# A change to a kernel

A Trainium2 kernel in Tile for eight cores. Each change is traced through the code before it is run; then its result is given, and at the end why.

## The inputs

From the reference program:

~~~python
kernel_name = 'mk_adaln_d1_jaxref_r4_1663d6'
~~~

The reference program's inputs, by name, type and shape, before any split over the cores:

~~~text
L0_attn_hidden_states: bfloat16 [2, 2048, 512]
L0_attn_in_proj_w: bfloat16 [2048, 512]
L0_attn_conv_w: bfloat16 [1024, 1, 4]
L0_attn_conv_b: bfloat16 [1024]
L0_attn_x_proj_w: bfloat16 [160, 1024]
L0_attn_dt_proj_w: bfloat16 [1024, 128]
L0_attn_dt_proj_b: bfloat16 [1024]
L0_attn_A_log: bfloat16 [1024, 16]
L0_attn_D: bfloat16 [1024]
L0_attn_out_proj_w: bfloat16 [512, 1024]
L0_ffn_factors: bfloat16 [8, 512, 512]
L0_ffn_bias: bfloat16 [512]
L0_c: bfloat16 [2, 512]
L0_wmod: bfloat16 [512, 3072]
~~~

## The kernel

This version passes the check below. Parts that the changes do not touch are left out, as marked.

~~~python
from contextlib import ExitStack
import numpy as np
import concourse.bass as bass
from concourse import mybir
BF = mybir.dt.bfloat16
F32 = mybir.dt.float32
AF = mybir.ActivationFunctionType
ALU = mybir.AluOpType
GROUPS = [list(range(8))]
W8 = ("core_a", "core_b", "hbm")
P = 128
NST = 16
EPS = 1e-5
NCH = 4
TC = 512
H = 256
NG = NCH * NST
WARM = 5
def input_shard_spec():
    return {
        "L0_attn_hidden_states": ("core_a", None, None),
        "L0_attn_x_proj_w": (None, W8),
        "L0_attn_dt_proj_w": (W8, None),
        "L0_attn_dt_proj_b": (W8,),
        "L0_attn_A_log": (W8, None),
        "L0_attn_D": (W8,),
        "L0_attn_out_proj_w": (None, W8),
        "L0_ffn_factors": (None, W8, None),
        "L0_wmod": (None, W8),
    }
def kernel(tc, ins, outs):
# ... lines 32 to 39 left out
    with ExitStack() as es:
        const = es.enter_context(tc.sbuf_pool(name="const", bufs=1))
        work = es.enter_context(tc.sbuf_pool(name="work", bufs=2))
        small = es.enter_context(tc.sbuf_pool(name="small", bufs=4))
        bcp = es.enter_context(tc.sbuf_pool(name="bcp", bufs=2))
        scp = es.enter_context(tc.sbuf_pool(name="scp", bufs=3))
        psm = es.enter_context(tc.psum_pool(name="psm", bufs=3))
# ... lines 47 to 51 left out
        def exchange(dst, src, **word):
            while open_colls:
                yield
            open_colls.append(1)
            ncoll[0] += 1
            with tc.collective(replica_groups=GROUPS, shared_outs=[dst], sems=1, stream=f"x{ncoll[0] % 4}") as cc:
                yield
                (recv,) = cc.sems
                inc = cc.remote_dma_broadcast_einops(dst, src, remote_sem=recv, **word)
                cc.wait_inc(recv, inc, acquire=[dst])
            open_colls.pop()
        def gather(dst, src, pat="R p f -> S p R f"):
            return exchange(dst, src, repeat=pat)
        def a2a(dst, src, pat="R p S f -> S p R f"):
            return exchange(dst, src, rearrange=pat)
        def run(g):
            for _ in g:
                pass
        zero1 = const.tile([P, 1], F32, name="zero1")
        nc.vector.memset(zero1[:], 0.0)
        warm = const.tile([P, 1], F32, name="warm")
        nc.scalar.activation(warm[:], zero1[:], AF.Silu)
        ones = const.tile([P, P], F32, name="ones")
        nc.gpsimd.memset(ones[:], 1.0)
        ident = const.tile([P, P], BF, name="ident")
        nc.gpsimd.affine_select(out=ident[:], in_=ones[:], pattern=[[1, P]], base=0, channel_multiplier=-1,
                                compare_op=ALU.is_equal, fill=0.0)
        cmod = const.tile([8, P], BF, name="cmod")
        nc.scalar.dma_start(out=cmod[:], in_=ins["L0_c"][:, :].rearrange("b (k p) -> (b k) p", p=P))
        wmod = bcp.tile([P, 4, 384], BF, name="wmod", tag="Ct")
        nc.sync.dma_start(out=wmod[:], in_=ins["L0_wmod"][:, :].rearrange("(k p) n -> p k n", p=P))
        convb = const.tile([8, P], BF, name="convb")
        nc.scalar.dma_start(out=convb[:], in_=ins["L0_attn_conv_b"][:].rearrange("(k p) -> k p", p=P))
        convw = const.tile([P, 8, 4], BF, name="convw")
        nc.scalar.dma_start(out=convw[:], in_=ins["L0_attn_conv_w"][:, :, :].rearrange("(k p) o t -> p k (o t)", p=P))
        winh = [bcp.tile([P, 4, 512], BF, name=f"winh{i}", tag="Bt") for i in range(2)]
        w_in = ins["L0_attn_in_proj_w"]
        def load_wh(i, eng=nc.sync):
            eng.dma_start(out=winh[i // 2][:, 2 * (i % 2):2 * (i % 2) + 2, :],
                              in_=w_in[i * 256:(i + 1) * 256, :].rearrange("(e p) h -> p e h", p=P))
        load_wh(0)
        pid = nc.sync.partition_id()
        q = pid % 4
        win = work.tile([P, 512], BF, name="win", tag="ot", bufs=1)
        xr = [const.tile([P, 512], BF, name=f"xr{c}") for c in range(NCH)]
        def load_x(c):
            nc.sync.dma_start(out=xr[c][:], in_=x[0, bass.ds(q * P + c * TC, P), :])
        xh = const.tile([P, 512], BF, name="xh")
        nc.vector.memset(xh[:], 0.0)
        x4 = x[0].rearrange("(c t) h -> c t h", c=NCH)
        t0 = (q * P + 509) % 512
        load_x(0)
        nc.sync.dma_start(out=xh[0:3, :], in_=x4[0, bass.ds(t0, 3), :])
        nc.sync.dma_start(out=xh[3:12, :], in_=x4[bass.ds((q + 3) // 4, 3), bass.ds(t0, 3), :])
        tab = const.tile([P, 4], F32, name="tab")
        nc.sync.dma_start(out=tab[:], in_=table_dram[bass.ds(pid, 1), :].rearrange("a b -> (a b)").partition_broadcast(P))
        load_x(1)
        load_wh(1)
        load_wh(2)
        wxp0 = const.tile([P, P], BF, name="wxp0")
        nc.sync.dma_start(out=wxp0[:], in_=ins["L0_attn_x_proj_w"][0:P, :])
        wxp1 = const.tile([32, P], BF, name="wxp1")
        nc.sync.dma_start(out=wxp1[:], in_=ins["L0_attn_x_proj_w"][P:160, :])
        nc.sync.dma_start(out=win[:], in_=w_in[bass.ds(pid * P + 1024, P), :])
        dtw = const.tile([P, P], BF, name="dtw")
        nc.sync.dma_start(out=dtw[:], in_=ins["L0_attn_dt_proj_w"][:, :])
        dtb = const.tile([1, P], BF, name="dtb")
        nc.sync.dma_start(out=dtb[:], in_=ins["L0_attn_dt_proj_b"][:].rearrange("(o p) -> o p", o=1))
        alog = const.tile([P, NST], BF, name="alog")
        nc.sync.dma_start(out=alog[:], in_=ins["L0_attn_A_log"][:, :])
        dvec = const.tile([P, 1], BF, name="dvec")
        nc.sync.dma_start(out=dvec[:], in_=ins["L0_attn_D"][:].rearrange("(p o) -> p o", o=1))
        load_x(2)
        load_x(3)
        wout = const.tile([P, 4, P], BF, name="wout")
        nc.sync.dma_start(out=wout[:], in_=ins["L0_attn_out_proj_w"][:, :].rearrange("(k p) e -> p k e", p=P))
        biasr = const.tile([1, 512], BF, name="biasr")
        nc.sync.dma_start(out=biasr[:], in_=ins["L0_ffn_bias"][:].rearrange("(o e) -> o e", o=1))
        epst = const.tile([P, 1], F32, name="epst")
        nc.gpsimd.memset(epst[:], EPS)
        nhalf = const.tile([P, 1], F32, name="nhalf")
        nc.gpsimd.memset(nhalf[:], -0.5)
        onesb = const.tile([16, P], BF, name="onesb")
        S = [const.tile([P, 4, 2, H + 2], BF, name=f"S{g}") for g in range(2)]
        for g in range(2):
            nc.gpsimd.memset(S[g][:, :, :, 0:1], 0.0)
        carry = const.tile([P, NST, 2, 1], BF, name="carry")
        nc.gpsimd.memset(carry[:], 0.0)
        nc.gpsimd.memset(onesb[:], 1.0)
        onesr = const.tile([1, TC], BF, name="onesr")
        nc.gpsimd.memset(onesr[:], 1.0)
        def ln_stats(src, rows, on_pool):
            if isinstance(src, list):
                st = small.tile([P, 2, 6], F32, name="st2", bufs=1)
                for i, s_ in enumerate(src):
                    nc.vector.bn_stats(st[:, i, :], s_)
            else:
                st = small.tile([P, 6], F32, name="st")
                nc.vector.bn_stats(st[:rows], src)
            mvt = small.tile([P, 2], F32, name="mvt")
            nc.vector.bn_aggr(mvt[:rows], st[:rows])
            rs = small.tile([P, 1], F32, name="rs")
            if on_pool:
                ve = small.tile([P, 1], F32, name="ve")
                nc.gpsimd.tensor_tensor(out=ve[:rows], in0=mvt[:rows, 1:2], in1=epst[:rows], op=ALU.add)
                nc.gpsimd.tensor_tensor(out=rs[:rows], in0=ve[:rows], in1=nhalf[:rows], op=ALU.pow)
            else:
                lv = small.tile([P, 1], F32, name="ve")
                nc.scalar.activation(lv[:rows], mvt[:rows, 1:2], AF.Ln, bias=epst[:rows])
                nc.scalar.activation(rs[:rows], lv[:rows], AF.Exp, scale=-0.5)
            return mvt, rs
        def normalize(src, rows, dst, st):
            nc.vector.tensor_scalar(out=dst, in0=src, scalar1=st[0][:rows, 0:1], scalar2=st[1][:rows],
                                    op0=ALU.subtract, op1=ALU.mult)
        WTh = [work.tile([P, 4, 512], BF, name=f"WT0{i}", tag=f"WT0{i}", bufs=1) for i in range(2)]
        WTg = work.tile([P, 8, 512], BF, name="WT1", tag="WT1", bufs=1)
        mods = const.tile([P, 6], F32, name="mods")
        modall = const.tile([P, 8, 6], F32, name="modall")
        gmod = gather(modall[:], mods[:])
        next(gmod)
        def transpose_w(src, pool_, tag):
            tp = pool_.tile([P, 512], BF, name="tpw", tag=tag)
            for k in range(4):
                nc.tensor.transpose(tp[:, k * P:(k + 1) * P], src[:, k * P:(k + 1) * P], ident[:])
            return tp
        def make_wt(e):
            pool_, tag = ((psb, "pb2"), (psb, "pb2"), (psb, "pb2"), (psb, "pb2"), (psy, "yp"), (psm, "mm"), (psb, "pb2"), (psb, "pb2"))[e]
            tp = transpose_w(winh[e // 4][:, e % 4, :], pool_, tag)
            if e == 0:
                nc.vector.tensor_copy(WTh[0][:, e, :], tp[:])
            else:
                nc.scalar.activation(WTh[e // 4][:, e % 4, :], tp[:], AF.Copy)
        def warm_pe(n):
            pw = psm.tile([P, 512], F32, name="pw", tag="mm")
            for _ in range(n):
                nc.tensor.matmul(pw[:], lhsT=ident[:], rhs=xr[0][:], start=True, stop=True)
        ctp = psm.tile([P, 8], BF, name="ctp", tag="mm")
        nc.tensor.transpose(ctp[:], cmod[:], ident[0:8, 0:8])
        csil = const.tile([P, 8], BF, name="csil")
        nc.scalar.activation(csil[:], ctp[:], AF.Silu)
        load_wh(3, nc.scalar)
        cbp = psm.tile([P, 8], BF, name="cbp", tag="mm")
        nc.tensor.transpose(cbp[:], convb[:], ident[0:8, 0:8])
        cbt = const.tile([P, 8], F32, name="cbt")
        nc.vector.tensor_copy(cbt[:], cbp[:])
        modp = psm.tile([P, 3, 2], F32, name="modp", tag="mm")
# ... lines 198 to 205 left out
        convwf = const.tile([P, 32], F32, name="convwf")
        nc.vector.tensor_copy(convwf[:], convw[:].rearrange("p k t -> p (k t)"))
        cdiag = work.tile([P, 32, P], BF, name="cdiag", tag="OR", bufs=1)
        def conv_diag(i):
            nc.gpsimd.affine_select(out=cdiag[:, i:i + 8, :], in_=convwf[:, i:i + 8].unsqueeze(2).to_broadcast([P, 8, P]),
                                    pattern=[[0, 8], [1, P]], base=0, channel_multiplier=-1,
                                    compare_op=ALU.is_equal, fill=0.0)
        xn0 = work.tile([P, 512], BF, name="xn0", bufs=1, tag="xn1")
        mv0 = const.tile([P, 2, 2], F32, name="mv0")
        sts0 = []
        for src in (xh, xr[0]):
            st = small.tile([P, 6], F32, name="st")
# ... lines 218 to 221 left out
        ve0 = const.tile([P, 2], F32, name="ve0")
        nc.gpsimd.tensor_tensor(out=ve0[:], in0=mv0[:, :, 1], in1=epst[:].to_broadcast([P, 2]), op=ALU.add)
        rs0 = const.tile([P, 2], F32, name="rs0")
# ... lines 225 to 230 left out
        st1 = small.tile([P, 6], F32, name="st")
# ... lines 232 to 234 left out
        tx = psm.tile([P, 4, P], BF, name="tx", tag="mm")
        for k in range(4):
            nc.tensor.transpose(tx[:, k, :], xn0[:, k * P:(k + 1) * P], ident[:])
        th = psm.tile([P, 4, 12], BF, name="th", tag="po", bufs=1)
# ... lines 239 to 241 left out
        mtmp = const.tile([P, 24], F32, name="mtmp")
        nc.vector.tensor_scalar(out=mtmp[:], in0=mv3[:, :, 0], scalar1=tab[:, 0:1], scalar2=None, op0=ALU.mult)
        m = const.tile([P, 24], F32, name="m")
        nc.vector.scalar_tensor_tensor(out=m[:], in0=mv3[:, :, 1], scalar=tab[:, 1:2], in1=mtmp[:], op0=ALU.mult, op1=ALU.add)
        ca1 = const.tile([P, 4], F32, name="ca1")
# ... lines 247 to 249 left out
        hTs = {(c,): const.tile([P, 4, 1, w], BF, name=f"hT{c}") for c in range(NCH)}
        def modulate(eng_scalar, dst, src, k):
            if eng_scalar:
                nc.scalar.activation(dst, src, AF.Identity, scale=ca1[:, k:k + 1], bias=sa[:, k:k + 1])
            else:
                nc.vector.tensor_scalar(out=dst, in0=src, scalar1=ca1[:, k:k + 1], scalar2=sa[:, k:k + 1], op0=ALU.mult, op1=ALU.add)
        hal = const.tile([P, 4, 12], F32, name="hal")
        def halo(c):
            nc.vector.tensor_tensor(out=hTs[(c,)][:, :, 0, 0:3], in0=hal[:, :, 3 * c:3 * c + 3], in1=sa.unsqueeze(2).to_broadcast([P, 4, 3]), op=ALU.add)
        h0 = hTs[(0,)]
        for k in range(4):
            modulate(0, h0[:, k, 0, 3:w], tx[:, k, :], k)
        nc.vector.tensor_tensor(out=hal[:], in0=th[:], in1=ca1[:].unsqueeze(2).to_broadcast([P, 4, 12]), op=ALU.mult)
        halo(0)
        nc.vector.tensor_scalar(out=h0[:, :, 0, 0:3], in0=h0[:, :, 0, 0:3], scalar1=tab[:, 2:3], scalar2=None, op0=ALU.mult)
        make_wt(4)
        make_wt(5)
        XPT = const.tile([P, 8, 160], BF, name="XPT")
        xp_my = const.tile([P, 160], BF, name="xp_my")
        tpx = psm.tile([P, 160], BF, name="tpx", tag="po", bufs=1)
        nc.tensor.transpose(tpx[:, 0:P], wxp0[:], ident[:])
        nc.tensor.transpose(tpx[:, P:160], wxp1[:], ident[0:32, 0:32])
        nc.vector.tensor_copy(xp_my[:], tpx[:])
        make_wt(6)
        make_wt(7)
        mv1 = small.tile([P, 2], F32, name="mvt")
        nc.vector.bn_aggr(mv1[:], st1[:])
        UA, GA, DL, BC = [None] * NCH, [None] * NCH, [None] * NCH, [None] * NCH
        def deint(ap):
            return ap.rearrange("p t (j two) -> p t two j", two=2)
        def par_out(ap):
            return ap.rearrange("p t (two j) -> p t two j", two=2)
        def inproj(chs, e, ):
            nt = len(chs)
            pp = psm.tile([P, nt, w], F32, name="ph", tag="mm")
            for k in range(4):
                nc.tensor.matmul(pp[:], lhsT=WTh[e // 4][:, e % 4, k * P:(k + 1) * P], rhs=hTs[chs][:, k, :, :], start=(k == 0), stop=(k == 3))
            return pp
        def evac_h(chs, e, pp, dve):
            hp = work.tile([P, len(chs), w], BF, name=f"hp{len(chs)}", bufs=3)
            if dve:
                nc.vector.tensor_copy(hp[:], pp[:])
            else:
                nc.scalar.activation(hp[:], pp[:], AF.Copy)
            return hp
        def conv(chs, e, hp, pool_, tag):
            pc = pool_.tile([P, len(chs), P], F32, name="pc", tag=tag)
            for t in range(4):
                nc.tensor.matmul(pc[:], lhsT=cdiag[:, e * 4 + t, :], rhs=hp[:, :, t:t + P], start=(t == 0), stop=(t == 3))
            return pc
        def evac_u(u, e, pc, silu):
            nc.scalar.activation(par_out(u[:, e]), deint(pc[:]), AF.Silu if silu else AF.Identity, bias=cbt[:, e:e + 1])
        def send_tile(nt, name):
            return work.tile([P, 8, nt, P], BF, name=name, tag=f"ugs{nt}", bufs=3 - nt)
        def recv_tile(nt, name):
            return const.tile([P, 8, nt, P], BF, name=name)
        step = [-1]
        def short(shape, dt_, name):
            po_free = 0 <= step[0] < 38
            return psm.tile(shape, dt_, name=name, tag="po" if po_free else "mm", bufs=1 if po_free else 3)
        def fl(t):
            return t[:].rearrange("p r t f -> p r (t f)")
        def xproj(chs, u):
            nt = len(chs)
            dl = work.tile([P, nt * P], BF, name="dl", bufs=1)
            bc = work.tile([32, nt * P], BF, name="bc", bufs=1)
            pd = psm.tile([P, nt, P], F32, name="pd", tag="mm")
            for e in range(8):
                nc.tensor.matmul(pd[:], lhsT=XPT[:, e, 0:P], rhs=u[:, e], start=(e == 0), stop=(e == 7))
            pb = psm.tile([32, nt, P], F32, name="pb", tag="mm")
            for e in range(8):
                nc.tensor.matmul(pb[:], lhsT=XPT[:, e, P:160], rhs=u[:, e], start=(e == 0), stop=(e == 7))
            yield
            nc.scalar.activation(dl[:], pd[:].rearrange("p t f -> p (t f)"), AF.Copy)
            nc.scalar.activation(bc[:], pb[:].rearrange("p t f -> p (t f)"), AF.Copy)
            yield dl, bc
        def send_dl_bc(chs, dl, bc):
            nt = len(chs)
            DLt = recv_tile(nt, f"DL{chs[0]}")
            yield from gather(fl(DLt), dl[:])
            for t, c in enumerate(chs):
                DL[c] = DLt[:, :, t, :]
            BCd = nc.dram_tensor(f"BC{chs[0]}", [32, nt * 2, 8, 64], BF)
            yield from gather(BCd[:, :, :, :], bc[:].rearrange("p (t j) -> p t j", j=64), "R p t j -> S p t R j")
            for t, c in enumerate(chs):
                BC[c] = BCd[:, 2 * t:2 * t + 2, :, :].rearrange("n t r j -> n t (r j)")
        def send_u(chs, u):
            Ut = recv_tile(len(chs), f"U{chs[0]}")
            yield from a2a(fl(Ut), fl(u))
            for t, c in enumerate(chs):
                UA[c] = Ut[:, :, t, :]
        def send_g(chs, gt):
            Gt = recv_tile(len(chs), f"G{chs[0]}")
            yield from a2a(fl(Gt), fl(gt))
            for t, c in enumerate(chs):
                GA[c] = Gt[:, :, t, :]
        def front_now(chs, u, px, side):
            pps, pcs = {}, {}
            for e in range(2):
# ... lines 349 to 366 left out
        def ln_late(c, e):
            if e == 0:
                sts[c] = ln_stats(xr[c][:], P, True)
            else:
                xns[c] = work.tile([P, 512], BF, name=f"xn{c}", tag=f"xn{c % 2}", bufs=1)
                normalize(xr[c][:], P, xns[c][:], sts[c])
        txs = {}
        def turn(c):
            txs[c] = psm.tile([P, 4, P], BF, name="tx", tag="mm")
            for k in range(4):
                nc.tensor.transpose(txs[c][:, k, :], xns[c][:, k * P:(k + 1) * P], ident[:])
        def side0(e):
            if e == 0:
                rs1 = small.tile([P, 1], F32, name="rs")
                ve1 = small.tile([P, 1], F32, name="ve")
# ... lines 382 to 392 left out
            if e in (8, 9):
                ln_late(e - 6, 0)
        u0 = send_tile(1, "u0")
        px = psy.tile([P, 2, TC], F32, name="px", tag="yp")
        front_now(c0, u0, px, side0)
        dl0 = work.tile([P, P], BF, name="dl", bufs=1)
        bc0 = work.tile([32, P], BF, name="bc", bufs=1)
        nc.scalar.activation(dl0[:], px[:, 0, 0:P], AF.Copy)
        for i in range(8):
            nc.tensor.matmul(px[0:32, 1, 0:P], lhsT=XPT[:, i, P:160], rhs=u0[:, i], start=(i == 0), stop=(i == 7))
        nc.vector.tensor_copy(bc0[:], px[0:32, 1, 0:P])
        run(send_dl_bc(c0, dl0, bc0))
        run(send_u(c0, u0))
        aneg = const.tile([P, NST], F32, name="aneg")
        tp = psm.tile([P, P], BF, name="tpd", tag="mm")
        nc.tensor.transpose(tp[:], dtw[:], ident[:])
        dtwt = const.tile([P, P], BF, name="dtwt")
        nc.vector.tensor_copy(dtwt[:], tp[:])
        dvf = const.tile([P, 1], F32, name="dvf")
        ddiag = const.tile([P, P], BF, name="ddiag")
        cb1 = m[:, 16:20]
        gvs = {}
        def constants():
            nc.gpsimd.tensor_copy(dvf[:], dvec[:])
            nc.gpsimd.tensor_tensor(out=ddiag[:], in0=ident[:], in1=dvf[:].to_broadcast([P, P]), op=ALU.mult)
            nc.vector.tensor_scalar(out=m[:, 16:20], in0=m[:, 16:20], scalar1=1.0, scalar2=None, op0=ALU.add)
            yield
            sg, ab = {}, {}
            gs = (("ga", m[:, 8:12]), ("gb", m[:, 20:24]))
            for nm, g_ in gs:
                sg[nm] = const.tile([P, 4], F32, name=nm + "s")
                nc.vector.tensor_scalar(out=sg[nm][:], in0=g_, scalar1=0.0, scalar2=2.0, op0=ALU.is_ge, op1=ALU.mult)
                ab[nm] = const.tile([P, 4], F32, name=nm + "a")
                nc.vector.scalar_tensor_tensor(out=ab[nm][:], in0=g_, scalar=-1.0, in1=g_, op0=ALU.mult, op1=ALU.max)
            yield
            for nm, _ in gs:
                nc.vector.tensor_scalar(out=ab[nm][:], in0=ab[nm][:], scalar1=0.25, scalar2=None, op0=ALU.max)
            yield
            for nm, _ in gs:
                gvs[nm] = const.tile([P, 4], F32, name=nm + "v")
                nc.vector.scalar_tensor_tensor(out=gvs[nm][:], in0=sg[nm][:], scalar=-1.0, in1=ab[nm][:], op0=ALU.add, op1=ALU.mult)
            yield
        def pview(ap):
            return ap.rearrange("p r (t j) -> p t r j", t=2)
        chunk = [dict() for _ in range(NCH)]
        def prep(c):
            d = chunk[c]
            while DL[c] is None:
                yield
            DLv = pview(DL[c])
            dt = work.tile([P, 2, TC], F32, name="dt")
            e1 = work.tile([P, 2, TC], F32, name="e1", bufs=1)
            def v_():
                pd = short([P, TC], F32, "pdt")
                nc.tensor.matmul(pd[:], lhsT=dtb[:], rhs=onesr[:], start=True, stop=False)
                nc.tensor.matmul(pd[:], lhsT=dtwt[:], rhs=DLv[:, v_.par], start=False, stop=True)
                return pd
            def plus(par, v):
                nc.vector.scalar_tensor_tensor(out=dt[:, par, :], in0=v[:], scalar=0.0, in1=e1[:, par, :], op0=ALU.max, op1=ALU.add)
            if c == 0:
                vs = []
                for v_.par in range(2):
                    vs.append(v_())
                    nc.scalar.activation(e1[:, v_.par, :], vs[-1][:], AF.Abs)
                yield
                dtu = work.tile([P, 2, TC], BF, name="dtu")
                dts = work.tile([P, TC], F32, name="dts")
                U = pview(UA[c])
                for par in range(2):
                    e1p = e1[:, par, :]
                    nc.scalar.activation(e1p, e1p, AF.Exp, scale=-1.0)
                    nc.scalar.activation(e1p, e1p, AF.Ln, bias=1.0)
                    plus(par, vs[par])
                    nc.vector.tensor_tensor(out=dtu[:, par].rearrange("p (r j) -> p r j", j=64), in0=dt[:, par].rearrange("p (r j) -> p r j", j=64), in1=U[:, par], op=ALU.mult)
                d.update(dt=dt, dts=dts, dtu=dtu, U=U)
                yield
                nc.vector.tensor_tensor(out=dts[:], in0=dt[:, 0, :], in1=dt[:, 1, :], op=ALU.add)
                return
            if True:
                v_.par = 0
                v = v_()
                yield
                nc.scalar.activation(e1[:, 0, :], v[:], AF.Abs)
                v_.par = 1
                v = v_()
                yield
                nc.scalar.activation(e1[:, 1, :], v[:], AF.Abs)
                yield
                nc.scalar.activation(e1[:], e1[:], AF.Exp, scale=-1.0)
                yield
                nc.scalar.activation(e1[:], e1[:], AF.Ln, bias=1.0)
                yield
                v_.par = 0
                v = v_()
                yield
                plus(0, v)
                v_.par = 1
                v = v_()
                yield
                plus(1, v)
                yield
            dts = work.tile([P, TC], F32, name="dts")
            nc.vector.tensor_tensor(out=dts[:], in0=dt[:, 0, :], in1=dt[:, 1, :], op=ALU.add)
            while UA[c] is None:
                yield
            U = pview(UA[c])
            dtu = work.tile([P, 2, TC], BF, name="dtu")
            nc.vector.tensor_tensor(out=dtu[:].rearrange("p t (r j) -> p t r j", j=64), in0=dt[:].rearrange("p t (r j) -> p t r j", j=64), in1=U, op=ALU.mult)
            d.update(dt=dt, dts=dts, dtu=dtu, U=U)
            yield
        gconst = constants()
        def side1(e):
            if e in (1, 2):
                ln_late(e + 1, 1)
            if 3 <= e < 7:
                next(gconst)
            if e == 6:
                next(pg0)
            if e == 7:
                halo(2)
                halo(3)
        u1 = send_tile(1, "u1")
        pg0 = prep(0)
        front_now(c1, u1, None, side1)
        nc.scalar.preload_act_table_set("natural_log_exp_and_others")
        nc.scalar.activation(aneg[:], alog[:], AF.Exp)
        nc.gpsimd.tensor_scalar(out=aneg[:], in0=aneg[:], scalar1=-1.0, scalar2=None, op0=ALU.mult)
        next(pg0)
        xg1 = xproj(c1, u1)
        next(xg1)
        def send_wg():
            tp = transpose_w(win, psm, "mm")
            wt_my = work.tile([P, 512], BF, name="wt_my", tag="xn2", bufs=1)
            nc.scalar.activation(wt_my[:], tp[:], AF.Copy)
            yield
            yield from gather(WTg[:], wt_my[:])
        def prep_q0(c):
            d = chunk[c]
            bs = small.tile([16, TC], BF, name="bs", bufs=1)
            nc.sync.dma_start(out=bs[:], in_=BC[c][0:16, 0, :])
            cs = small.tile([16, TC], BF, name="cs", bufs=1)
# ... lines 534 to 536 left out
            bcm = small.tile([16, TC], BF, name="bcm", bufs=1)
# ... lines 538 to 542 left out
            q0 = work.tile([P, TC], BF, name="q0")
            nc.scalar.activation(q0[:], pq[:], AF.Copy)
            yield
            nc.gpsimd.tensor_tensor(out=q0[:], in0=q0[:], in1=d["dtu"][:, 0, :], op=ALU.mult)
            d["q0"] = q0
            yield
        def silu_run(*tiles):
            for t_ in tiles:
                f = t_[:].rearrange("p e t f -> p (e t f)")
                nc.scalar.activation(f, f, AF.Silu)
            nc.scalar.preload_act_table_set("natural_log_exp_and_others")
        raw = [()]
        def front(chs):
# ... lines 556 to 558 left out
            for k in range(5):
                cur = None
                if k < 4:
                    cur = psm.tile([P, nt, P], BF, name="tph", tag="mm")
# ... lines 563 to 570 left out
            for e in range(10):
                if 1 <= e <= 8:
                    hps[e - 1] = evac_h(chs, e - 1, pps.pop(e - 1), False)
                if e >= 3:
                    evac_u(u, e - 3, pcs.pop(e - 3), False)
                if e < 8:
                    pps[e] = inproj(chs, e)
                if e >= 2:
                    pcs[e - 2] = conv(chs, e - 2, hps.pop(e - 2), psm, "mm")
                yield
            evac_u(u, 7, pcs.pop(7), False)
            yield
            silu_run(u, *raw[0])
            raw[0] = ()
            yield
            yield
            xg = xproj(chs, u)
            next(xg)
            yield
            dl, bc = next(xg)
            yield
            yield from send_dl_bc(chs, dl, bc)
            yield from send_u(chs, u)
        def send1():
            dl, bc = next(xg1)
            yield
            yield from send_dl_bc(c1, dl, bc)
            yield from send_u(c1, u1)
        def gates(chs):
            gt = send_tile(2, f"g{chs[0]}")
            prev = None
            for e in range(9):
                if e > 0:
                    nc.scalar.activation(par_out(gt[:, e - 1]), deint(prev[:]), AF.Copy)
                if e == 8:
                    break
                pp = prev = psm.tile([P, 2, P], F32, name="pg", tag="mm")
                for t, c in enumerate(chs):
                    for k in range(4):
                        nc.tensor.matmul(pp[:, t, :], lhsT=WTg[:, e, k * P:(k + 1) * P], rhs=hTs[(c,)][:, k, 0, 3:w], start=(k == 0), stop=(k == 3))
                yield
            raw[0] = (gt,)
            while raw[0]:
                yield
            yield from send_g(chs, gt)
        wts = {}
        def out_prep():
            tp = short([P, 512], BF, "tpo")
            for k in range(4):
                nc.tensor.transpose(tp[:, k * P:(k + 1) * P], wout[:, k, :], ident[:])
            wo_my = work.tile([P, 512], BF, name="wo_my", tag="xn0", bufs=1)
            nc.scalar.activation(wo_my[:], tp[:], AF.Copy)
            yield
            fac = work.tile([P, 4, 512], BF, name="fac", bufs=1)
            for i in range(2):
                nc.sync.dma_start(out=fac[64 * i:64 * i + 64], in_=ins["L0_ffn_factors"][4 * i:4 * i + 4, :, :].rearrange("r p e -> p r e"))
            id2 = const.tile([P, 64], BF, name="id2")
            nc.gpsimd.tensor_tensor(out=id2[:], in0=ident[:, 0:64], in1=ident[:, 64:P], op=ALU.add)
            WOF = const.tile([P, 12, 512], BF, name="WOF")
            WO, WF = WOF[:, 0:8], WOF[:, 8:12]
            yield from gather(WO, wo_my[:])
            wts.update(WO=WO, WF=WF)
            dgs, rows = {}, {}
            for nm in ("ga", "gb"):
                dgs[nm] = work.tile([P, 4, P], F32, name="dg", bufs=2)
                for k in range(4):
                    nc.gpsimd.tensor_tensor(out=dgs[nm][:, k, :], in0=ident[:], in1=gvs[nm][:, k:k + 1].to_broadcast([P, P]), op=ALU.mult)
                    if k % 2:
                        yield
            pf = short([64, 512], F32, "pf")
            for r in range(4):
                nc.tensor.matmul(pf[:], lhsT=id2[:], rhs=fac[:, r, :], start=(r == 0), stop=(r == 3))
            wf_my = work.tile([64, 512], BF, name="wf_my", tag="xn0", bufs=1)
            nc.scalar.activation(wf_my[:], pf[:], AF.Copy, scale=float(8 ** -0.5))
            yield
            for nm in ("ga", "gb"):
# ... lines 647 to 649 left out
                rows[nm] = work.tile([P, 512], BF, name=nm + "row", bufs=1)
                nc.scalar.activation(rows[nm][:], rp[:], AF.Copy)
                yield
            WFd = nc.dram_tensor("WFd", [8, 64, 512], BF)
# ... lines 654 to 659 left out
            br = const.tile([1, 512], BF, name="br")
# ... lines 661 to 665 left out
        def send_y(c):
            YR = work.tile([P, 8, P], BF, name="YR")
            chunk[c]["YR"] = YR
            yield from a2a(YR[:], chunk[c]["ys"][:])
        late = []
        def out_phase(c):
            YR = chunk[c]["YR"]
            last = c == NCH - 1
            if last:
                pos = [psm.tile([P, H], F32, name=f"po{i}", tag=t_, bufs=n_) for i, (t_, n_) in enumerate((("po", 1), ("mm", 3)))]
            else:
                po = psm.tile([P, 512], F32, name="po", tag="mm" if c == 1 else "po", bufs=3 if c == 1 else 1)
# ... lines 678 to 693 left out
            if not last:
                nm = small.tile([P, 1], F32, name="nm")
# ... lines 696 to 699 left out
            xn2 = [work.tile([P, H], BF, name=f"xn2{i}", bufs=1) for i in range(2)]
# ... lines 701 to 707 left out
            h2 = [work.tile([P, 2, P], BF, name=f"h2{i}", bufs=1) for i in range(2)]
            for i in range(2):
                tp = psm.tile([P, 2, P], BF, name="tp2", tag="mm")
# ... lines 711 to 719 left out
            if not last:
                OR = work.tile([P, 8, 512], BF, name="OR", tag=("OR", "WT1", "OR")[c], bufs=1)
            def store(cols, eng=nc.sync):
                for b in range(2):
                    eng.dma_start(out=out[b, c * TC:(c + 1) * TC, cols].rearrange("(q p) h -> p q h", p=P), in_=OR[:, 4 * b:4 * b + 4, cols])
            def ffn(cols):
                nc.tensor.matmul(po[:, cols], lhsT=onesb[0:1, :], rhs=wts["br"][:, cols], start=False, stop=False, skip_group_check=True)
                for k in range(4):
                    nc.tensor.matmul(po[:, cols], lhsT=h2[k // 2][:, k % 2, :], rhs=wts["WF"][:, k, cols], start=False, stop=(k == 3), skip_group_check=True)
            if not last:
# ... lines 730 to 732 left out
                ot = work.tile([P, 512], BF, name="ot", bufs=1)
# ... lines 734 to 742 left out
            for i in range(2):
                cols = slice(i * H, (i + 1) * H)
                nc.tensor.matmul(pos[i][:], lhsT=onesb[0:1, :], rhs=wts["br"][:, cols], start=False, stop=False, skip_group_check=True)
                for k in range(4):
                    nc.tensor.matmul(pos[i][:], lhsT=h2[k // 2][:, k % 2, :], rhs=wts["WF"][:, k, cols], start=False, stop=(k == 3), skip_group_check=True)
                ots.append(work.tile([P, H], BF, name="oth", bufs=2))
                if i:
                    nc.vector.tensor_copy(ots[i][:], pos[i][:])
                else:
                    nc.scalar.activation(ots[i][:], pos[i][:], AF.Copy)
            ORs = [work.tile([P, 8, H], BF, name=f"OR{i}", tag=f"WT0{i}", bufs=1) for i in range(2)]
            for i in range(2):
                run(gather(ORs[i][:], ots[i][:]))
            for i in range(2):
                for b in range(2):
                    nc.sync.dma_start(out=out[b, c * TC:(c + 1) * TC, i * H:(i + 1) * H].rearrange("(q p) h -> p q h", p=P),
                                      in_=ORs[i][:, 4 * b:4 * b + 4, :])
            yield
        Bts, Cts, As, Bs, Zs, yps = {}, {}, {}, {}, {}, {}
        def load_b(k):
            if 2 * k < NG:
                c, n = divmod(2 * k, NST)
                Bts[k] = bcp.tile([P, 2, 2, TC], BF, name="Bt", tag="Bt")
                nc.sync.dma_start(out=Bts[k][:], in_=BC[c][n:n + 2].partition_broadcast(P))
        def load_c(k):
            if 2 * k < NG:
                c, n = divmod(2 * k, NST)
                Cts[k] = bcp.tile([P, 2, 2, TC], BF, name="Ct", tag="Ct")
                nc.sync.dma_start(out=Cts[k][:], in_=BC[c][16 + n:18 + n].partition_broadcast(P))
        def exps(g):
            if g >= NG:
                return
            c, n = divmod(g, NST)
            d = chunk[c]
            assert "dt" in d, (g, [t[1].__name__ for t in tasks])
            a01 = scp.tile([P, 2, TC], BF, name="a01", bufs=5)
            for t in ([slice(0, 1), slice(1, 2)] if g == 0 else [slice(0, 2)]):
                nc.scalar.activation(a01[:, t], d["dt"][:, t], AF.Exp, scale=aneg[:, n:n + 1])
            a2 = scp.tile([P, TC], F32, name="a2", bufs=4)
            nc.scalar.activation(a2[:], d["dts"][:], AF.Exp, scale=aneg[:, n:n + 1])
            As[g] = (a01, a2)
        def input_b(g):
            if g >= NG:
                return
            c, n = divmod(g, NST)
            b = scp.tile([P, 2, TC], BF, name="b")
            nc.vector.tensor_tensor(out=b[:], in0=chunk[c]["dtu"][:], in1=Bts[g // 2][:, g % 2], op=ALU.mult)
            Bs[g] = b
        def input_p(g):
            if g >= NG:
                return
            b = Bs[g]
            pr = scp.tile([P, TC], BF, name="pr", bufs=2)
            nc.vector.tensor_tensor(out=pr[:], in0=As[g][0][:, 1, :], in1=b[:, 0, :], op=ALU.mult)
            pb2 = psb.tile([P, TC], F32, name="pb2")
            nc.tensor.matmul(pb2[:], lhsT=ident[:], rhs=b[:, 1, :], start=True, stop=False)
            nc.tensor.matmul(pb2[:], lhsT=ident[:], rhs=pr[:], start=False, stop=True)
            Bs[g] = pb2
        def scan(g):
            c, n = divmod(g, NST)
            s = S[n // 4 % 2]
            a2 = As[g][1]
            pb2 = Bs.pop(g)
            for bb in range(2):
                sl = slice(bb * H, (bb + 1) * H)
                nc.vector.tensor_tensor_scan(out=s[:, n % 4, bb, 1:H + 1], data0=a2[:, sl], data1=pb2[:, sl],
                                             initial=s[:, n % 4, bb, 0:1], op0=ALU.mult, op1=ALU.add)
        def outputs(g):
            c, n = divmod(g, NST)
            s = S[n // 4 % 2]
            a01 = As.pop(g)[0]
            z = scp.tile([P, 2, TC], BF, name="z", bufs=4)
            Ct = Cts[g // 2]
# ... lines 816 to 819 left out
            w_ = scp.tile([P, 2, H], BF, name="w")
# ... lines 821 to 829 left out
        def accumulate(g):
# ... lines 831 to 834 left out
            if n == 0:
                yps[c] = psy.tile([P, 2, TC], F32, name="yp")
                for par in range(2):
                    nc.tensor.matmul(yps[c][:, par, :], lhsT=ddiag[:], rhs=d["U"][:, par], start=True, stop=False)
# ... lines 839 to 842 left out
        def finish_y(c):
            ys = work.tile([P, 8, P], BF, name="ys", bufs=1)
            ysv = ys[:].rearrange("p r (j t) -> p t r j", t=2)
            ypv = yps[c][:].rearrange("p t (r j) -> p t r j", j=64)
            if c < NCH - 1:
                nc.vector.tensor_tensor(out=ysv, in0=ypv, in1=pview(GA[c]), op=ALU.mult)
            else:
                for par in (1, 0):
                    nc.vector.tensor_tensor(out=ysv[:, par], in0=ypv[:, par], in1=pview(GA[c])[:, par], op=ALU.mult)
            chunk[c]["ys"] = ys
        LAG = 3
        tasks = []
        TASKS = [
# ... lines 856 to 927 left out
~~~

## The check

Each version is built for the chip and then run in the instruction-level simulator with its race detector on. The run must end, and the outputs must be finite and agree with the reference within bounds. A version can fail by a data race, a semaphore race, a deadlock, NaN or inf, wrong values, a read of memory that it has not written, or a refusal by the build. The simulator fills memory that was never written with NaN and refuses most reads of bytes that still belong to an earlier tile. Tile gives a tile its slot at its first write; tiles of one tag take their slots in the order in which the code first writes them, while other ready work may be reordered; a deadlock over slots is found when the kernel is built.

## Change 1, to the kernel above

~~~diff
--- before.py
+++ after.py
@@ -84,10 +84,10 @@
         nc.scalar.dma_start(out=convb[:], in_=ins["L0_attn_conv_b"][:].rearrange("(k p) -> k p", p=P))
         convw = const.tile([P, 8, 4], BF, name="convw")
         nc.scalar.dma_start(out=convw[:], in_=ins["L0_attn_conv_w"][:, :, :].rearrange("(k p) o t -> p k (o t)", p=P))
-        winh = [bcp.tile([P, 4, 512], BF, name=f"winh{i}", tag="Bt") for i in range(2)]
+        winh = work.tile([P, 8, 512], BF, name="winh", tag="WOF", bufs=1)
         w_in = ins["L0_attn_in_proj_w"]
         def load_wh(i, eng=nc.sync):
-            eng.dma_start(out=winh[i // 2][:, 2 * (i % 2):2 * (i % 2) + 2, :],
+            eng.dma_start(out=winh[:, 2 * i:2 * i + 2, :],
                               in_=w_in[i * 256:(i + 1) * 256, :].rearrange("(e p) h -> p e h", p=P))
         load_wh(0)
         pid = nc.sync.partition_id()
@@ -176,7 +176,7 @@
             return tp
         def make_wt(e):
             pool_, tag = ((psb, "pb2"), (psb, "pb2"), (psb, "pb2"), (psb, "pb2"), (psy, "yp"), (psm, "mm"), (psb, "pb2"), (psb, "pb2"))[e]
-            tp = transpose_w(winh[e // 4][:, e % 4, :], pool_, tag)
+            tp = transpose_w(winh[:, e, :], pool_, tag)
             if e == 0:
                 nc.vector.tensor_copy(WTh[0][:, e, :], tp[:])
             else:
@@ -274,7 +274,7 @@
         make_wt(7)
         mv1 = small.tile([P, 2], F32, name="mvt")
         nc.vector.bn_aggr(mv1[:], st1[:])
-        UA, GA, DL, BC = [None] * NCH, [None] * NCH, [None] * NCH, [None] * NCH
+        UA, GA, DL, BC, BD = [None] * NCH, [None] * NCH, [None] * NCH, [None] * NCH, [None] * NCH
         def deint(ap):
             return ap.rearrange("p t (j two) -> p t two j", two=2)
         def par_out(ap):
@@ -313,16 +313,34 @@
             nt = len(chs)
             dl = work.tile([P, nt * P], BF, name="dl", bufs=1)
             bc = work.tile([32, nt * P], BF, name="bc", bufs=1)
-            pd = psm.tile([P, nt, P], F32, name="pd", tag="mm")
+            pdb = psm.tile([P, 2, P], F32, name="pd", tag="mm")
+            pd = pdb[:, 0:1]
             for e in range(8):
                 nc.tensor.matmul(pd[:], lhsT=XPT[:, e, 0:P], rhs=u[:, e], start=(e == 0), stop=(e == 7))
             pb = psm.tile([32, nt, P], F32, name="pb", tag="mm")
             for e in range(8):
                 nc.tensor.matmul(pb[:], lhsT=XPT[:, e, P:160], rhs=u[:, e], start=(e == 0), stop=(e == 7))
+            bt_mm(pdb[0:64, 1, 0:NST], u)
             yield
             nc.scalar.activation(dl[:], pd[:].rearrange("p t f -> p (t f)"), AF.Copy)
             nc.scalar.activation(bc[:], pb[:].rearrange("p t f -> p (t f)"), AF.Copy)
-            yield dl, bc
+            bd = diag_b(pdb[0:64, 1, 0:NST])
+            yield dl, bc, bd
+        def bt_mm(pb_, u):
+            for e in range(8):
+                nc.tensor.matmul(pb_, lhsT=u[:, e, 0, 64:P], rhs=XPT[:, e, P:P + NST], start=(e == 0), stop=(e == 7))
+        def diag_b(pb_):
+            bt = work.tile([64, NST], F32, name="btok", bufs=1)
+            nc.scalar.activation(bt[:], pb_, AF.Copy)
+            bd = work.tile([64, NST, 64], BF, name="bd", bufs=1)
+            nc.gpsimd.affine_select(out=bd[:], in_=bt[:].unsqueeze(2).to_broadcast([64, NST, 64]),
+                                    pattern=[[0, NST], [1, 64]], base=0, channel_multiplier=-1,
+                                    compare_op=ALU.is_equal, fill=0.0)
+            return bd
+        def send_bd(c, bd):
+            BDd = nc.dram_tensor(f"BD{c}", [8, 64, NST * 64], BF)
+            yield from gather(BDd[:, :, :], bd[:].rearrange("p n j -> p (n j)"), "R p f -> S R p f")
+            BD[c] = BDd[:, :, :].rearrange("(rb r2) p (n j) -> (r2 p) rb n j", r2=2, j=64)
         def send_dl_bc(chs, dl, bc):
             nt = len(chs)
             DLt = recv_tile(nt, f"DL{chs[0]}")
@@ -400,9 +418,12 @@
         nc.scalar.activation(dl0[:], px[:, 0, 0:P], AF.Copy)
         for i in range(8):
             nc.tensor.matmul(px[0:32, 1, 0:P], lhsT=XPT[:, i, P:160], rhs=u0[:, i], start=(i == 0), stop=(i == 7))
+        bt_mm(px[0:64, 1, P:P + NST], u0)
         nc.vector.tensor_copy(bc0[:], px[0:32, 1, 0:P])
+        bd0 = diag_b(px[0:64, 1, P:P + NST])
         run(send_dl_bc(c0, dl0, bc0))
         run(send_u(c0, u0))
+        run(send_bd(0, bd0))
         aneg = const.tile([P, NST], F32, name="aneg")
         tp = psm.tile([P, P], BF, name="tpd", tag="mm")
         nc.tensor.transpose(tp[:], dtw[:], ident[:])
@@ -449,56 +470,64 @@
                 return pd
             def plus(par, v):
                 nc.vector.scalar_tensor_tensor(out=dt[:, par, :], in0=v[:], scalar=0.0, in1=e1[:, par, :], op0=ALU.max, op1=ALU.add)
+            dtu = work.tile([P, 2, TC], BF, name="dtu")
+            dtT = work.tile([P, 4, P], BF, name="dtT")
+            dts = work.tile([P, TC], F32, name="dts")
+            def by_u(par):
+                nc.vector.tensor_tensor(out=dtu[:, par].rearrange("p (r j) -> p r j", j=64), in0=dt[:, par].rearrange("p (r j) -> p r j", j=64), in1=pview(UA[c])[:, par], op=ALU.mult)
+            def turn_dtu():
+                tp = short([P, 4, P], BF, "tpt")
+                for k in range(4):
+                    nc.tensor.transpose(tp[:, k, :], dtu[:, 1, k * P:(k + 1) * P], ident[:])
+                nc.scalar.activation(dtT[:], tp[:], AF.Copy)
+            def sum_dt():
+                nc.vector.tensor_tensor(out=dts[:], in0=dt[:, 0, :], in1=dt[:, 1, :], op=ALU.add)
             if c == 0:
-                vs = []
-                for v_.par in range(2):
-                    vs.append(v_())
-                    nc.scalar.activation(e1[:, v_.par, :], vs[-1][:], AF.Abs)
-                yield
-                dtu = work.tile([P, 2, TC], BF, name="dtu")
-                dts = work.tile([P, TC], F32, name="dts")
-                U = pview(UA[c])
-                for par in range(2):
+                vs = {}
+                for v_.par in (1, 0):
+                    vs[v_.par] = v_()
+                    nc.scalar.activation(e1[:, v_.par, :], vs[v_.par][:], AF.Abs)
+                yield
+                for par in (1, 0):
                     e1p = e1[:, par, :]
                     nc.scalar.activation(e1p, e1p, AF.Exp, scale=-1.0)
                     nc.scalar.activation(e1p, e1p, AF.Ln, bias=1.0)
                     plus(par, vs[par])
-                    nc.vector.tensor_tensor(out=dtu[:, par].rearrange("p (r j) -> p r j", j=64), in0=dt[:, par].rearrange("p (r j) -> p r j", j=64), in1=U[:, par], op=ALU.mult)
-                d.update(dt=dt, dts=dts, dtu=dtu, U=U)
-                yield
-                nc.vector.tensor_tensor(out=dts[:], in0=dt[:, 0, :], in1=dt[:, 1, :], op=ALU.add)
+                    by_u(par)
+                turn_dtu()
+                d.update(dt=dt, dts=dts, dtu=dtu, dtT=dtT, U=pview(UA[c]))
+                yield
+                sum_dt()
                 return
-            if True:
-                v_.par = 0
-                v = v_()
-                yield
-                nc.scalar.activation(e1[:, 0, :], v[:], AF.Abs)
-                v_.par = 1
-                v = v_()
-                yield
-                nc.scalar.activation(e1[:, 1, :], v[:], AF.Abs)
-                yield
-                nc.scalar.activation(e1[:], e1[:], AF.Exp, scale=-1.0)
-                yield
-                nc.scalar.activation(e1[:], e1[:], AF.Ln, bias=1.0)
-                yield
-                v_.par = 0
-                v = v_()
-                yield
-                plus(0, v)
-                v_.par = 1
-                v = v_()
-                yield
-                plus(1, v)
-                yield
-            dts = work.tile([P, TC], F32, name="dts")
-            nc.vector.tensor_tensor(out=dts[:], in0=dt[:, 0, :], in1=dt[:, 1, :], op=ALU.add)
+            v_.par = 1
+            v = v_()
+            yield
+            nc.scalar.activation(e1[:, 1, :], v[:], AF.Abs)
+            v_.par = 0
+            v = v_()
+            yield
+            nc.scalar.activation(e1[:, 0, :], v[:], AF.Abs)
+            yield
+            nc.scalar.activation(e1[:], e1[:], AF.Exp, scale=-1.0)
+            yield
+            nc.scalar.activation(e1[:], e1[:], AF.Ln, bias=1.0)
+            yield
+            v_.par = 1
+            v = v_()
+            yield
             while UA[c] is None:
                 yield
-            U = pview(UA[c])
-            dtu = work.tile([P, 2, TC], BF, name="dtu")
-            nc.vector.tensor_tensor(out=dtu[:].rearrange("p t (r j) -> p t r j", j=64), in0=dt[:].rearrange("p t (r j) -> p t r j", j=64), in1=U, op=ALU.mult)
-            d.update(dt=dt, dts=dts, dtu=dtu, U=U)
+            plus(1, v)
+            by_u(1)
+            v_.par = 0
+            v = v_()
+            yield
+            plus(0, v)
+            sum_dt()
+            turn_dtu()
+            yield
+            by_u(0)
+            d.update(dt=dt, dts=dts, dtu=dtu, dtT=dtT, U=pview(UA[c]))
             yield
         gconst = constants()
         def side1(e):
@@ -587,14 +616,16 @@
             xg = xproj(chs, u)
             next(xg)
             yield
-            dl, bc = next(xg)
+            dl, bc, bd = next(xg)
             yield
             yield from send_dl_bc(chs, dl, bc)
+            yield from send_bd(chs[0], bd)
             yield from send_u(chs, u)
         def send1():
-            dl, bc = next(xg1)
+            dl, bc, bd = next(xg1)
             yield
             yield from send_dl_bc(c1, dl, bc)
+            yield from send_bd(1, bd)
             yield from send_u(c1, u1)
         def gates(chs):
             gt = send_tile(2, f"g{chs[0]}")
@@ -626,7 +657,7 @@
                 nc.sync.dma_start(out=fac[64 * i:64 * i + 64], in_=ins["L0_ffn_factors"][4 * i:4 * i + 4, :, :].rearrange("r p e -> p r e"))
             id2 = const.tile([P, 64], BF, name="id2")
             nc.gpsimd.tensor_tensor(out=id2[:], in0=ident[:, 0:64], in1=ident[:, 64:P], op=ALU.add)
-            WOF = const.tile([P, 12, 512], BF, name="WOF")
+            WOF = work.tile([P, 12, 512], BF, name="WOF", tag="WOF", bufs=1)
             WO, WF = WOF[:, 0:8], WOF[:, 8:12]
             yield from gather(WO, wo_my[:])
             wts.update(WO=WO, WF=WF)
@@ -758,12 +789,16 @@
                     nc.sync.dma_start(out=out[b, c * TC:(c + 1) * TC, i * H:(i + 1) * H].rearrange("(q p) h -> p q h", p=P),
                                       in_=ORs[i][:, 4 * b:4 * b + 4, :])
             yield
+        BDs = {}
         Bts, Cts, As, Bs, Zs, yps = {}, {}, {}, {}, {}, {}
         def load_b(k):
             if 2 * k < NG:
                 c, n = divmod(2 * k, NST)
-                Bts[k] = bcp.tile([P, 2, 2, TC], BF, name="Bt", tag="Bt")
-                nc.sync.dma_start(out=Bts[k][:], in_=BC[c][n:n + 2].partition_broadcast(P))
+                Bts[k] = bcp.tile([P, 2, TC], BF, name="Bt", tag="Bt")
+                nc.sync.dma_start(out=Bts[k][:], in_=BC[c][n:n + 2, 0, :].partition_broadcast(P))
+                if n % 4 == 0:
+                    BDs[k // 2] = bcp.tile([P, 4, 4, 64], BF, name="BD", bufs=3)
+                    nc.sync.dma_start(out=BDs[k // 2][:], in_=BD[c][:, :, n:n + 4, :])
         def load_c(k):
             if 2 * k < NG:
                 c, n = divmod(2 * k, NST)
@@ -785,18 +820,22 @@
             if g >= NG:
                 return
             c, n = divmod(g, NST)
-            b = scp.tile([P, 2, TC], BF, name="b")
-            nc.vector.tensor_tensor(out=b[:], in0=chunk[c]["dtu"][:], in1=Bts[g // 2][:, g % 2], op=ALU.mult)
+            b = scp.tile([P, TC], BF, name="b")
+            nc.vector.tensor_tensor(out=b[:], in0=chunk[c]["dtu"][:, 0], in1=Bts[g // 2][:, g % 2], op=ALU.mult)
             Bs[g] = b
         def input_p(g):
             if g >= NG:
                 return
+            d = chunk[g // NST]
             b = Bs[g]
             pr = scp.tile([P, TC], BF, name="pr", bufs=2)
-            nc.vector.tensor_tensor(out=pr[:], in0=As[g][0][:, 1, :], in1=b[:, 0, :], op=ALU.mult)
+            nc.vector.tensor_tensor(out=pr[:], in0=As[g][0][:, 1, :], in1=b[:], op=ALU.mult)
             pb2 = psb.tile([P, TC], F32, name="pb2")
-            nc.tensor.matmul(pb2[:], lhsT=ident[:], rhs=b[:, 1, :], start=True, stop=False)
-            nc.tensor.matmul(pb2[:], lhsT=ident[:], rhs=pr[:], start=False, stop=True)
+            for r in range(8):
+                rows = slice(64 * (r % 2), 64 * (r % 2) + 64)
+                nc.tensor.matmul(pb2[:, 64 * r:64 * r + 64], lhsT=d["dtT"][rows, r // 2, :], rhs=BDs[g // 4][rows, r // 2, g % 4, :],
+                                 start=True, stop=False, skip_group_check=True)
+            nc.tensor.matmul(pb2[:], lhsT=ident[:], rhs=pr[:], start=False, stop=True, skip_group_check=True)
             Bs[g] = pb2
         def scan(g):
             c, n = divmod(g, NST)
~~~

### Trace

1. Hunks in order.
- `winh` becomes one `[P, 8, 512]` tile in `work`, tag `WOF`, bufs=1. `load_wh` and `make_wt` index it directly.
- A list `BD` is added.
- `xproj` puts `pd` in column block 0 of `pdb` (`[P, 2, P]` F32, one bank) and `bt_mm` in block 1. `diag_b` builds `bd`; `send_bd` gathers it to DRAM.
- Chunk 0 writes `px[64 rows, 1, 128:144]` and sends `bd0`.
- `prep` works on parity 1 first, and adds `dtT` and a PSUM tile `tpt`.
- `front` and `send1` send `bd`.
- `WOF` moves from `const` to `work`.
- `load_b` halves `Bt` and adds `BDs` (bufs=3).
- `input_b` makes only parity 0. `input_p` replaces one identity matmul with eight K=64 matmuls into `pb2`.

2. `winh` and `WOF` share a slot. Load i writes blocks 2i and 2i+1: 0..1 at i=0, 6..7 at i=3. `make_wt(e)` reads block e; the last printed calls are `make_wt(6)` and `make_wt(7)`. `WOF` is first written in `out_prep`, by `gather(WO, wo_my[:])`. `winh`'s last reader does not depend on `WOF`, so the slot frees without a cycle. The slot is sized to the larger tile, 12*512*2 = 12288 bytes, the same size `WOF` had in `const`.

3. Space. `Bt` drops from 4096 to 2048 bytes over two slots (-4096), and `b` from 2048 to 1024 over three (-3072). `BD` adds 3*2048 = 6144, `dtT` 2*1024 = 2048, `bd` 2048 and `btok` 64. The net growth is about 3136 bytes. The full total cannot be formed with lines left out, so no refusal is claimed.

4. Does `bt_mm` spoil another group in its bank? In `xproj` the `pd` group ends with `stop=(e == 7)` before `bt_mm` begins. `bt_mm`'s start clears bits in that bank for quadrants 0 and 1, but not data. Nothing accumulates into `pd` later; it is only read. Chunk 0 is alike: the `px[0:32, 1, 0:P]` group is complete first. `diag_b` copies PSUM to SBUF on the Scalar engine, then `affine_select` on gpsimd reads only `bt` in SBUF, so gpsimd meets no PSUM. Closed by the order of the two loops.

5. Are the indices of the diagonal right? `par_out` puts parity 1 at columns 64..127 of `u`, and `u[:, e, 0, 64:P]` takes these. The output is 64 tokens by 16 states. `bd[p, n, j]` keeps B where j equals p. The gather makes `[8, 64, 1024]`. The view `(r2 p) rb n j` merges r2 (stride 64*1024) with p (stride 1024), which is a regular step. For r=0 the read is rows 0..63, rb=0; r=3 is rows 64..127, rb=1; r=7 is rows 64..127, rb=3. `dtT` block k holds tokens 128k..128k+127 of parity 1 in (r, j) order, hence r//2 and r%2 match. `Bt` reads `BC[c][n:n+2, 0, :]`, parity 0. The mathematics intended is right.

6. `BD` readiness. For chunk 0, `run(send_bd(0, bd0))` assigns it before any load. For later chunks the task list that orders `send_bd` against `load_b` is left out, so nothing is concluded. `BDs[g // 4]` is set when n % 4 == 0, k even: k=0 gives key 0 for g=0..3, k=2 gives key 1. Keys match.

7. `prep`. For c≥1 the printed yields number nine both before and after, apart from the waits on `DL` and `UA`, and `d.update` stays before the last. `turn_dtu` reads `dtu[:, 1]` after `by_u(1)`, and `by_u(0)` precedes `d.update`. `v` for parity 1 is held through the `UA` wait, but `plus(1, v)` depends on no later `po` tile. For c=0 both parities are written before `turn_dtu`. Closed by `by_u(par)` inside the loop.

8. `input_p`, first trip g=0. `pb2` is `[P, 512]` F32, 2048 bytes, one bank, all four quadrants. r=0: `rows` 0:64, columns 0:64. r=1: `rows` 64:128, columns 64:128. r=2 returns to rows 0:64, and so on to r=7 with rows 64:128, columns 448:512. The operands start at partitions 0 and 64 with K=64, so odd and even r sit in different row tiles of one tiling mode. Does anything order r=0 and r=1? Both are in the TensorE queue, with disjoint columns, and no instruction between them waits. The Trainium skill's PSUM page says that different row tiles may not access one bank at the same time, that software must synchronise them, and that two such writes into one bank and quadrant raise the collision error. The TensorE page says that matmuls in different row groups run concurrently, starting about 4 ns apart, so in-order completion does not keep them apart. Tile gives TensorE pairs queue order only, which does not suffice across row tiles. Here both write 128 output partitions, so all four quadrants overlap, seven times per g. Finding: an unordered PSUM bank conflict in the first `input_p`, repeated for every g.

9. The bits of the same bank. Each r has `start=True`. By the PSUM page a start clears bits over the whole 2 KiB bank in the written quadrants. After r=7 only columns 448..511 have the bit set. The last matmul, `lhsT=ident[:], rhs=pr[:], start=False`, covers 0..511: it adds on 448..511 and overwrites 0..447. Seven of the eight blocks lose the parity 1 input term. `skip_group_check=True` does not change the bits. Finding: wrong finite values in `scan` from g=0, visible only in the final comparison.

10. Weighing. Both faults lie in the eight-matmul loop and hold on every schedule. The bank conflict is met while the run is under way, at r=0 and r=1 of the first state; the lost terms show only when outputs are compared. Should the detector take the TensorE queue as order enough, the wrong values of step 9 remain. The forecast is a PSUM bank conflict reported as a race, with wrong values as the second candidate.

Verdict before the run: it fails with a data race (chance of passing: 6 in 100).

### Result

The version failed with a data race.

~~~text
concourse.bass_interp.WorkerRaceCondition: Worker process crashed during simulation: 1 (exit code 1), 2 (exit code 1), 3 (exit code 1), 4 (exit code 1), 7 (exit code 1)
Worker 1 raised bass_rust.PsumBankConflict: PSUM bank conflict (core 0): PE WRITE(pb2_748) and the earlier PE WRITE(pb2_748) both use PSUM bank 4, partitions 0-31, and nothing orders them: the earlier instruction is PE instruction #506 and engine PE is only synchronized with PE instructions through #456. PSUM collision: two Tensor Engine matmuls from different row tiles (stationary operands at SBUF partitions 0 and 64, tiling mode 64x128) write the same PSUM bank quadrant (partitions 0-127 and 0-127) without ordering. The PE array runs different row tiles of one tiling mode concurrently; on tr [cut]
Prior Instruction I-749 :  PE Matmult wait:S[DMAHW1_88]>=64 out=[dt.float32@pb2_748_set:[[512, 128], [1, 64]]] in=[dt.bfloat16@BD_726_set:[[1024, 64], [1, 64]], dt.bfloat16@dtT_652_set:[[512, 64], [1, 128]]] start_tensor_calc=True stop_tensor_calc=False tile_size=(64, 128) tile_position=(0, 0) ldweights=False  layer=timed_kernel
Current Instruction I-750 :  PE Matmult out=[dt.float32@pb2_748_set+64:[[512, 128], [1, 64]]] in=[dt.bfloat16@BD_726_set+65536:[[1024, 64], [1, 64]], dt.bfloat16@dtT_652_set+32768:[[512, 64], [1, 128]]] start_tensor_calc=True stop_tensor_calc=False tile_size=(64, 128) tile_position=(64, 0) ldweights=False  layer=timed_kernel
Prior Instruction Traceback:
File "kernel.py", line 924, in kernel
input_p(0)
File "kernel.py", line 836, in input_p
nc.tensor.matmul(pb2[:, 64 * r:64 * r + 64], lhsT=d["dtT"][rows, r // 2, :], rhs=BDs[g // 4][rows, r // 2, g % 4, :],
~~~

## Trying a fix

Steps 8 and 9 found this. The message's #506, prior I-749, and I-750 are r=0 and r=1 of `input_p(0)`, both writing `pb2_748` in bank 4 from row tiles 0 and 64; its end is cut. One row tile for all eight blocks and one clearing start per bank are tried. Zeros in `dtT` supply the first without enlarging `BD`.

~~~diff
--- before.py
+++ after.py
@@ -471,14 +471,21 @@
             def plus(par, v):
                 nc.vector.scalar_tensor_tensor(out=dt[:, par, :], in0=v[:], scalar=0.0, in1=e1[:, par, :], op0=ALU.max, op1=ALU.add)
-            dtu = work.tile([P, 2, TC], BF, name="dtu")
-            dtT = work.tile([P, 4, P], BF, name="dtT")
+            dtu = work.tile([P, 1, TC], BF, name="dtu")
+            dtT = work.tile([P, 8, P], BF, name="dtT")
             dts = work.tile([P, TC], F32, name="dts")
             def by_u(par):
-                nc.vector.tensor_tensor(out=dtu[:, par].rearrange("p (r j) -> p r j", j=64), in0=dt[:, par].rearrange("p (r j) -> p r j", j=64), in1=pview(UA[c])[:, par], op=ALU.mult)
+                if par:
+                    dst = dtT[:, 0:4, :].rearrange("p k (h j) -> p (k h) j", j=64)
+                else:
+                    dst = dtu[:, 0].rearrange("p (r j) -> p r j", j=64)
+                nc.vector.tensor_tensor(out=dst, in0=dt[:, par].rearrange("p (r j) -> p r j", j=64), in1=pview(UA[c])[:, par], op=ALU.mult)
             def turn_dtu():
                 tp = short([P, 4, P], BF, "tpt")
                 for k in range(4):
-                    nc.tensor.transpose(tp[:, k, :], dtu[:, 1, k * P:(k + 1) * P], ident[:])
-                nc.scalar.activation(dtT[:], tp[:], AF.Copy)
+                    nc.tensor.transpose(tp[:, k, :], dtT[:, k, :], ident[:])
+                nc.vector.memset(dtT[:], 0.0)
+                dtz = dtT[:].rearrange("p (k h) f -> p k h f", h=2)
+                for h in range(2):
+                    nc.scalar.activation(dtz[64 * h:64 * h + 64, :, h, :], tp[64 * h:64 * h + 64, :, :], AF.Copy)
             def sum_dt():
                 nc.vector.tensor_tensor(out=dts[:], in0=dt[:, 0, :], in1=dt[:, 1, :], op=ALU.add)
@@ -833,7 +840,6 @@
             pb2 = psb.tile([P, TC], F32, name="pb2")
             for r in range(8):
-                rows = slice(64 * (r % 2), 64 * (r % 2) + 64)
-                nc.tensor.matmul(pb2[:, 64 * r:64 * r + 64], lhsT=d["dtT"][rows, r // 2, :], rhs=BDs[g // 4][rows, r // 2, g % 4, :],
-                                 start=True, stop=False, skip_group_check=True)
+                nc.tensor.matmul(pb2[:, 64 * r:64 * r + 64], lhsT=d["dtT"][:, r, :], rhs=BDs[g // 4][:, r // 2, g % 4, :],
+                                 start=(r == 0), stop=False, skip_group_check=True)
             nc.tensor.matmul(pb2[:], lhsT=ident[:], rhs=pr[:], start=False, stop=True, skip_group_check=True)
             Bs[g] = pb2
~~~

All nine matmuls into `pb2` now have K=128, so no two row tiles meet. The half of each `dtT` block that belongs to the other r is zero, and only r=0 clears the bits, so the last matmul adds on all 512 columns. `dtT` grows by 2048 bytes over two slots and `dtu` shrinks by as much. The main risks are a left-out reader of `dtu` parity 1 and a left-out task order between `send_bd` and `load_b`. Chance of passing: 77 in 100.

The patched version passed the check.

The run confirms that the kernel passes with the new loop and the zero-padded `dtT`; it was not run on a chip. The patch cures the conflict and gives up the K=64 depth: half of each product is now with zeros. The sentence "Steps 8 and 9 found this" above is too wide: the message reports step 8's conflict alone. No run tests `start=(r == 0)` by itself, so one start per bank is not shown to be needed.

## Why change 1 failed

Order in the TensorE queue is not enough for two writes to one PSUM bank quadrant when they come from different row tiles of one tiling mode. The rule is in the Trainium skill's PSUM page, and the message applies it.

Before the change both matmuls into `pb2` used `lhsT=ident[:]` on all 128 partitions, so there was one row tile, and queue order sufficed.

A chip would be harmed by the failing version: the PSUM page measured error 1004 for such writes at four or more fp32 columns, and each write here has 64.

The trace in hindsight. Step 8 decided it, with the right pair, tile mode and bank sharing; its seven neighbouring pairs per g recount correctly.

Step 9's finding, "wrong finite values in `scan` from g=0", is not confirmed for this check, and neither are step 10's "Both faults" that "hold on every schedule" and its fallback, "the wrong values of step 9 remain". The failing run stopped at the conflict before any values were compared, and the patched version changed the row tiles and the starts together. By the PSUM page, if `start=True` sets `first_mm`, the last start clears the bank's bits and 448 columns are overwritten. Nothing printed shows how `start` is carried to that flag, and the chip case is not run. A single start at r=0 is right under the page's rule.

The sum of 3136 bytes in step 3 and nine yields in step 7 recount correctly. Step 6 left the hidden task order open; the pass supports it in the simulator.

To carry over. When matmuls read slices of the contraction partitions, check whether two of them start at different partitions and write one PSUM bank quadrant: disjoint columns and TensorE queue order do not separate different row tiles of one tiling mode.
